# A change to a kernel

A Trainium2 kernel in Tile for eight cores. Each change is traced through the code before it is run; then its result is given, and at the end why.

## The inputs

From the reference program:

~~~python
kernel_name = 'mk_xattn_ffn_d1_seqx_r4_f427bd'
~~~

The reference program's inputs, by name, type and shape, before any split over the cores:

~~~text
x: bfloat16 [16, 128, 256]
ctx_1024: bfloat16 [16, 128, 256]
L0_xattn_wq: bfloat16 [256, 256]
L0_xattn_bq: bfloat16 [256]
L0_xattn_wk: bfloat16 [256, 256]
L0_xattn_bk: bfloat16 [256]
L0_xattn_wv: bfloat16 [256, 256]
L0_xattn_bv: bfloat16 [256]
L0_ffn_Wg: bfloat16 [256, 8]
L0_ffn_bg: bfloat16 [8]
L0_ffn_W1: bfloat16 [8, 256, 1024]
L0_ffn_b1: bfloat16 [8, 1024]
L0_ffn_W2: bfloat16 [8, 1024, 256]
L0_ffn_b2: bfloat16 [8, 256]
~~~

## The kernel

This version passes the check below.

~~~python
import contextlib
import itertools
import concourse.bass as bass
import concourse.tile as tile
from concourse import dve_ops
from concourse import mybir
from concourse.libnrt import (
    PhysicalAddress,
    get_dma_mask_from_physical,
    logical_to_physical_core_id,
)
F32 = mybir.dt.float32
BF16 = mybir.dt.bfloat16
I32 = mybir.dt.int32
U32 = mybir.dt.uint32
ALU = mybir.AluOpType
ACT = mybir.ActivationFunctionType
AX = mybir.AxisListType
ENG = mybir.EngineType
NE = 8
WIN = 256
def input_shard_spec():
    cores = ("core_a", "core_b", "hbm")
    return {"x": (cores, None, None), "ctx_1024": (cores, None, None)}
def kernel(tc, ins, outs):
    nc = tc.nc
    out = outs[0]
    x_d, ctx_d = ins["x"], ins["ctx_1024"]
    nosync = mybir.DependencyInfo(
        mybir.DependencyClass.NoSync, mybir.DependencyReason.DATA
    )
    def after(inst, dep):
        tc.add_manual_dep(inst.ins, dep.ins.name, nosync, reason="shape register")
    with contextlib.ExitStack() as st:
        cst = st.enter_context(tc.sbuf_pool(name="cst", bufs=1))
        wrk = st.enter_context(tc.sbuf_pool(name="wrk", bufs=1))
        st.enter_context(tc.manual_schedule(engines={ENG.PE, ENG.Activation, ENG.DVE}))
        def sb(shape, dt, name):
            return cst.tile(shape, dt, name=name)
        def tmp(shape, name, dt=F32):
            return wrk.tile(shape, dt, name=name)
        kpn = "(k p) n -> p k n"
        x_sb = sb([128, 2, 256], BF16, "x_sb")
        nc.sync.dma_start(x_sb[:], x_d[:, :, :].rearrange("b t d -> t b d"))
        c_sb = sb([128, 2, 256], BF16, "c_sb")
        nc.scalar.dma_start(c_sb[:], ctx_d[:, :, :].rearrange("b t d -> t b d"))
        wkn = sb([128, 2, 256], BF16, "wkn")
        nc.sync.dma_start(wkn[:], ins["L0_xattn_wk"][:, :].rearrange(kpn, p=128))
        wqn = sb([128, 2, 256], BF16, "wqn")
        nc.scalar.dma_start(wqn[:], ins["L0_xattn_wq"][:, :].rearrange(kpn, p=128))
        nc.scalar.preload_act_table(ACT.Exp)
        wv = sb([128, 2, 256], BF16, "wv")
        nc.sync.dma_start(wv[:], ins["L0_xattn_wv"][:, :].rearrange(kpn, p=128))
        bv_b = sb([128, 256], BF16, "bv_b")
        nc.sync.dma_start(bv_b[:], ins["L0_xattn_bv"][:].partition_broadcast(128))
        wg_bf = sb([128, 2, 8], BF16, "wg_bf")
        for k in range(2):
            nc.sync.dma_start(
                wg_bf[:, k, :],
                ins["L0_ffn_Wg"][:, :].rearrange("(g k q) n -> k g q n", g=4, k=2)[k],
            )
        bg_b = sb([128, 8], BF16, "bg_b")
        nc.sync.dma_start(bg_b[:], ins["L0_ffn_bg"][:].partition_broadcast(128))
        b1n = sb([128, 128], BF16, "b1n")
        nc.scalar.dma_start(
            b1n[0:64, :], ins["L0_ffn_b1"][:, :].rearrange("e (a p) -> (e a) p", p=128)
        )
        w1 = [sb([128, 2, 1024], BF16, f"w1_{e}") for e in range(NE)]
        w2 = [sb([128, 8, 256], BF16, f"w2_{e}") for e in range(NE)]
        for e in range(NE):
            nc.sync.dma_start(w1[e][:], ins["L0_ffn_W1"][e, :, :].rearrange(kpn, p=128))
        for e in range(NE):
            nc.sync.dma_start(w2[e][:], ins["L0_ffn_W2"][e, :, :].rearrange(kpn, p=128))
        ident = sb([128, 128], BF16, "ident")
        nc.gpsimd.memset(ident[:], 0.0)
        nc.gpsimd.affine_select(
            out=ident[:], in_=ident[:], compare_op=ALU.not_equal, fill=1.0, base=0,
            pattern=[[-1, 128]], channel_multiplier=1,
        )
        bqrow = sb([128, 16, 32], BF16, "bqrow")
        nc.vector.memset(bqrow[:], 0.0)
        nc.gpsimd.dma_start(
            bqrow[0:1, :, 0:16], ins["L0_xattn_bq"][:].rearrange("(o h d) -> o h d", o=1, d=16)
        )
        warm_w = sb([128, 512], BF16, "warm_w")
        nc.vector.memset(warm_w[:], 0.5)
        mhalf = sb([128, 2], F32, "mhalf")
        nc.gpsimd.memset(mhalf[:], -0.5)
        wk = sb([128, 2, 16, 32], BF16, "wk")
        wq = sb([128, 2, 16, 32], BF16, "wq")
        nc.vector.memset(wk[:], 0.0)
        nc.vector.memset(wq[:], 0.0)
        ones = sb([128, 128], BF16, "ones")
        nc.vector.memset(ones[:], 1.0)
        negm = [[sb([128, 4, 32], BF16, f"negm{b}{p}") for p in range(2)] for b in range(2)]
        for b in range(2):
            nc.vector.memset(negm[b][0][:], 0.0)
            nc.gpsimd.memset(negm[b][1][:], 0.0)
        kc = sb([1, 4], I32, "kc")
        for i, v in enumerate((1, WIN, 2, 4)):
            nc.gpsimd.memset(kc[0:1, i:i + 1], v)
        v_sb = sb([128, 2, 16, 17], BF16, "v_sb")
        nc.gpsimd.memset(v_sb[:, :, :, 16:17], 1.0)
        selm = sb([128, 4, 4], BF16, "selm")
        nc.gpsimd.memset(selm[:], 0.0)
        nc.gpsimd.affine_select(
            out=selm[:], in_=selm[:], compare_op=ALU.not_equal, fill=1.0, base=0,
            pattern=[[-32, 4], [-1, 4]], channel_multiplier=1,
        )
        x1 = sb([128, 2, 256], F32, "x1")
        cT = sb([128, 2, 256], BF16, "cT")
        xT = sb([128, 2, 256], BF16, "xT")
        kT = sb([128, 2, 4, 128], BF16, "kT")
        qT = sb([128, 2, 4, 128], BF16, "qT")
        xn = sb([128, 2, 256], BF16, "xn")
        mT = sb([128, 2, 128], BF16, "mT")
        pT = sb([128, 2, 4, 4, 128], BF16, "pT")
        x1T = sb([128, 2, 2, 128], F32, "x1T")
        x2 = sb([128, 2, 256], BF16, "x2")
        lg = sb([128, 2, 8], F32, "lg")
        mask = sb([128, 2, 8], F32, "mask")
        b1T = sb([128, 64], BF16, "b1T")
        m2 = sb([128, 2, 2, 8], BF16, "m2")
        rk = sb([128, 2, 8], F32, "rk")
        nb = sb([128, 2], F32, "nb")
        mx = sb([128, 2, 8], F32, "mx")
        mi = sb([128, 2, 8], U32, "mi")
        wgc = sb([128, 2, 8], F32, "wgc")
        hv = "p k (h d) -> p k h d"
        def bs(b):
            return slice(b * 128, (b + 1) * 128)
        def loads(ap, eng, lo, hi):
            _, vals = nc.values_load_multi_w_load_instructions(
                ap, engines=[eng], min_val=lo, max_val=hi,
                skip_runtime_bounds_check_because="token counts of 256 tokens",
            )
            return vals
        with tc.psum_pool(name="pa", bufs=1, reuse_waits="tile") as pa:
            def bank(i, dt=F32):
                n = 512 if dt == F32 else 1024
                return pa.tile([128, n], dt, name=f"bank{i}", tag=f"k{i}", bufs=1)
            def keep_busy(tile_, n, heads=16):
                for _ in range(n):
                    nc.tensor.matmul(
                        tile_[:, 0:heads * 32], lhsT=warm_w[:, 0:128], rhs=warm_w[:, 0:heads * 32],
                        start=True, stop=True,
                    )
            wb = bank(7)
            keep_busy(wb, 4)
            mva = sb([128, 2, 2], F32, "mva")
            rsa = sb([128, 2], F32, "rsa")
            s6 = [tmp([128, 6], f"as{b}") for b in range(2)]
            vea = tmp([128, 2], "vea")
            def stats(b):
                nc.vector.bn_aggr(mva[:, b, :], s6[b][:])
                nc.vector.tensor_scalar(
                    vea[:, b:b + 1], mva[:, b, 1:2], 1e-5, None, op0=ALU.add
                )
                return nc.gpsimd.tensor_tensor(
                    rsa[:, b:b + 1], vea[:, b:b + 1], mhalf[:, 0:1], op=ALU.pow
                )
            def normed(b):
                nc.vector.tensor_scalar(
                    xn[:, b, :], x_sb[:, b, :], mva[:, b, 0:1], rsa[:, b:b + 1],
                    op0=ALU.subtract, op1=ALU.mult,
                )
            nc.vector.bn_stats(s6[0][:], x_sb[:, 0, :])
            stats(0)
            nc.vector.tensor_copy(wk[:, :, :, 0:16], wkn[:].rearrange(hv, d=16))
            nc.vector.bn_stats(s6[1][:], x_sb[:, 1, :])
            normed(0)
            pow1 = stats(1)
            nc.vector.tensor_copy(wq[:, :, :, 0:16], wqn[:].rearrange(hv, d=16))
            def later(inst):
                after(inst, pow1)
            identf = sb([128, 128], F32, "identf")
            later(nc.gpsimd.tensor_copy(identf[:], ident[:]))
            xb = sb([128, 2, 256], F32, "xb")
            later(nc.gpsimd.tensor_tensor(
                xb[:], x_sb[:], bv_b[:, None, :].to_broadcast([128, 2, 256]), op=ALU.add
            ))
            utri = sb([128, 128], BF16, "utri")
            later(nc.gpsimd.memset(utri[:], 0.0))
            later(nc.gpsimd.affine_select(
                out=utri[:], in_=utri[:], compare_op=ALU.is_gt, fill=1.0, base=0,
                pattern=[[-1, 128]], channel_multiplier=1,
            ))
            iota = dict(allow_small_or_imprecise_dtypes=True)
            io8 = sb([128, 8], F32, "io8")
            later(nc.gpsimd.iota(io8[:], pattern=[[1, 8]], base=0, channel_multiplier=0, **iota))
            io1 = sb([128, 256], BF16, "io1")
            later(nc.gpsimd.iota(io1[:], pattern=[[1, 256]], base=1, channel_multiplier=0, **iota))
            pm = sb([128, 2, 8, 256], BF16, "pm")
            later(nc.gpsimd.memset(pm[:, 0, :, 128:256], 0.0))
            later(nc.gpsimd.memset(b1n[64:128, :], 0.0))
            ios = sb([128, 512], BF16, "ios")
            later(nc.gpsimd.iota(ios[:], pattern=[[1, 512]], base=-256, channel_multiplier=0, **iota))
            iot = sb([128, 2], F32, "iot")
            later(nc.gpsimd.iota(iot[:], pattern=[[128, 2]], base=1, channel_multiplier=1, **iota))
            tci = sb([128, 2, 2, 2], BF16, "tci")
            for i in range(2):
                later(nc.gpsimd.tensor_copy(tci[:, :, i, 0], iot[:]))
            cwb = sb([128, 2, 128], BF16, "cwb")
            later(nc.gpsimd.memset(cwb[:], 0.0))
            b2t = sb([128, 256], BF16, "b2t")
            later(nc.gpsimd.memset(b2t[:], 0.0))
            nc.gpsimd.dma_start(b2t[0:8, :], ins["L0_ffn_b2"][:, :])
            every = [sb([128, 2, 256], BF16, f"every{r}") for r in range(1, 8)]
            for b in range(2):
                tpc = bank(b, BF16)
                tpcv = tpc[:, 0:256].rearrange("p (k n) -> p k n", k=2)
                for k in range(2):
                    nc.tensor.transpose(tpcv[:, k, :], c_sb[:, b, k * 128:(k + 1) * 128], ident[:])
                nc.scalar.copy(cT[:, :, bs(b)], tpcv)
            def proj(w, g, k):
                return w[:, k, 4 * g:4 * g + 4, :].rearrange("p h d -> p (h d)")
            def keys(b, ps, groups):
                for g in groups:
                    for k in range(2):
                        nc.tensor.matmul(
                            ps[:, g * 128:(g + 1) * 128], lhsT=proj(wk, g, k), rhs=cT[:, k, bs(b)],
                            start=k == 0, stop=k == 1,
                        )
            def flip(b, i):
                tp = bank(i, BF16)
                for k in range(2):
                    nc.tensor.transpose(
                        tp[:, k * 128:(k + 1) * 128], xn[:, b, k * 128:(k + 1) * 128], ident[:]
                    )
                nc.vector.tensor_copy(
                    xT[:, :, bs(b)], tp[:, 0:256].rearrange("p (k n) -> p k n", k=2)
                )
            def queries(b, i):
                ps = bank(i)
                for g in range(4):
                    o = ps[:, g * 128:(g + 1) * 128]
                    nc.tensor.matmul(
                        o, lhsT=bqrow[:, 4 * g:4 * g + 4, :].rearrange("p h d -> p (h d)"),
                        rhs=ones[:], start=True, stop=False,
                    )
                    for k in range(2):
                        nc.tensor.matmul(
                            o, lhsT=proj(wq, g, k), rhs=xT[:, k, bs(b)], start=False, stop=k == 1
                        )
                nc.scalar.mul(qT[:, b, :, :], ps[:].rearrange("p (g n) -> p g n", g=4), 0.25)
            def scores(b, tags, warm=0):
                sbk = [bank(t) for t in tags]
                keep_busy(sbk[0], warm)
                for g in range(4):
                    for j in range(4):
                        r = slice(32 * j, 32 * j + 16)
                        nc.tensor.matmul(
                            sbk[j][:, g * 128:(g + 1) * 128], lhsT=qT[r, b, g, :], rhs=kT[r, b, g, :],
                            start=True, stop=True,
                        )
                return sbk
            def maxes(b, p, sbk):
                for j in (2 * p, 2 * p + 1):
                    nc.vector.tensor_reduce(
                        negm[b][p][:, j, 0:4], sbk[j][:].rearrange("p (g n) -> p g n", g=4),
                        axis=AX.X, op=ALU.max, negate=True,
                    )
            def flip_max(b, p, i, copy):
                tp = bank(i, BF16)
                nc.tensor.transpose(
                    tp[:, 0:128], negm[b][p][:].rearrange("p a c -> p (a c)"), ident[:]
                )
                r = slice(64 * p, 64 * p + 64)
                copy(mT[r, b, :], tp[r, 0:128])
            def shifted(b, p, tbk, groups):
                for g in groups:
                    for i in range(2):
                        j = 2 * p + i
                        r = slice(32 * j, 32 * j + 16)
                        rr = slice(32 * j, 32 * j + 32)
                        o = tbk[i][:, g * 128:(g + 1) * 128]
                        nc.tensor.matmul(
                            o, lhsT=selm[rr, j, g:g + 1].to_broadcast([32, 128]), rhs=mT[rr, b, :],
                            start=True, stop=False,
                        )
                        nc.tensor.matmul(
                            o, lhsT=kT[r, b, g, :], rhs=qT[r, b, g, :], start=False, stop=True
                        )
            def exp(b, p, i, tbk):
                nc.scalar.activation(
                    pT[:, b, 2 * p + i, :, :], tbk[i][:].rearrange("p (g n) -> p g n", g=4), ACT.Exp
                )
            def values(b, po, js):
                pov = po[:, 0:272].rearrange("p (h d) -> p h d", h=16)
                for j in js:
                    for g in range(4):
                        nc.tensor.matmul(
                            pov[:, 4 * g + j, :], lhsT=pT[:, b, j, g, :],
                            rhs=v_sb[:, b, 4 * g + j, :], start=True, stop=True,
                        )
                return pov.rearrange("p (g j) d -> p g j d", j=4)
            mvf = sb([128, 2, 2], F32, "mvf")
            rsf = sb([128, 2], F32, "rsf")
            at = [tmp([128, 4, 4, 16], f"at{b}") for b in range(2)]
            f6 = [tmp([128, 6 * (b + 1)], f"fs{b}") for b in range(2)]
            ve = [tmp([128, 1], f"fve{b}") for b in range(2)]
            rd = [tmp([128, 4, 4], f"rd{b}") for b in range(2)]
            def attended(b, pov, js):
                pv = pov[:, :, js, :]
                r = rd[b][:, :, js]
                yield nc.vector.reciprocal(r, pv[:, :, :, 16])
                n = js.stop - js.start
                a_ = at[b][:, :, js, :]
                yield nc.vector.tensor_tensor(
                    a_, pv[:, :, :, 0:16], r[:, :, :, None].to_broadcast([128, 4, n, 16]),
                    op=ALU.mult,
                )
                gj = "p (g j d) -> p g j d"
                yield nc.vector.tensor_tensor(
                    x1[:, b, 64 * js.start:64 * js.stop].rearrange(gj, g=4, j=n), a_,
                    xb[:, b, :].rearrange(gj, g=4, j=4)[:, :, js, :], op=ALU.add,
                )
            powf = {}
            def moments(b):
                if b == 0:
                    yield nc.vector.bn_stats(f6[b][:], x1[:, b, :])
                yield nc.vector.bn_aggr(mvf[:, b, :], f6[b][:])
                v = nc.vector.tensor_scalar(ve[b][:], mvf[:, b, 1:2], 1e-5, None, op0=ALU.add)
                powf[b] = nc.gpsimd.tensor_tensor(rsf[:, b:b + 1], ve[b][:], mhalf[:, 0:1], op=ALU.pow)
                yield v
            def gate_flip(b, k, ps):
                nc.tensor.transpose(ps, x1[:, b, 128 * k:128 * k + 128], identf[:])
            def gate_mm(b, gp_, ks):
                for k in ks:
                    nc.tensor.matmul(
                        gp_[:, 0:8], lhsT=x1T[:, b, k, :], rhs=wgc[:, k, :],
                        start=k == 0, stop=k == 1,
                    )
            def top2(b, gp_):
                yield nc.vector.scalar_tensor_tensor(
                    lg[:, b, :], in0=gp_[:, 0:8], scalar=rsf[:, b:b + 1], in1=bg_b[:],
                    op0=ALU.mult, op1=ALU.add,
                )
                yield nc.vector.max(mx[:, b, :], lg[:, b, :])
                yield nc.vector.max_index(mi[:, b, :], mx[:, b, :], lg[:, b, :])
                yield nc.vector.tensor_tensor(
                    m2[:, b, :, :], mi[:, b, 0:2][:, :, None].to_broadcast([128, 2, 8]),
                    io8[:, None, :].to_broadcast([128, 2, 8]), op=ALU.is_equal,
                )
                yield nc.vector.tensor_tensor(
                    mask[:, b, :], m2[:, b, 0, :], m2[:, b, 1, :], op=ALU.add
                )
            def pl(ap):
                return ap.rearrange("p (g k q) -> p k g q", k=2, g=4)
            def x1p(b):
                return x1[:, b, :].rearrange("p (k g q) -> p k g q", k=2, g=4)
            def norm2(b):
                nc.vector.scalar_tensor_tensor(
                    nb[:, b:b + 1], in0=mvf[:, b, 0:1], scalar=-1.0, in1=rsf[:, b:b + 1],
                    op0=ALU.mult, op1=ALU.mult,
                )
                nc.scalar.activation(
                    pl(x2[:, b, :]), x1p(b), ACT.Identity, bias=nb[:, b:b + 1],
                    scale=rsf[:, b:b + 1],
                )
            def rank(o, m, b, start, stop):
                for i in range(2):
                    nc.tensor.matmul(
                        o, lhsT=m[:], rhs=m2[:, b, i, :], start=start and i == 0,
                        stop=stop and i == 1,
                    )
            def run(*gens):
                gens = list(gens)
                while gens:
                    for g in list(gens):
                        if next(g, None) is None:
                            gens.remove(g)
            def windows(e):
                for b in range(2):
                    window(b, e)
            def window(b, e, raw=None):
                n = 128 * (b + 1)
                if raw is None:
                    nc.vector.tensor_scalar(
                        pm[:, b, e, 0:n], io1[:, 0:n], rk[:, b, e:e + 1], None, op0=ALU.is_equal
                    )
                else:
                    nc.vector.tensor_scalar(
                        pm[:, b, e, 0:n], io1[:, 0:n], raw[:, e:e + 1], mask[:, b, e:e + 1],
                        op0=ALU.is_equal, op1=ALU.mult,
                    )
            keep_busy(wb, 1)
            ps = bank(2)
            keys(0, ps, [0, 1])
            flip(0, 3)
            keys(0, ps, [2, 3])
            nc.scalar.copy(kT[:, 0, :, :], ps[:].rearrange("p (g n) -> p g n", g=4))
            normed(1)
            queries(0, 0)
            flip(1, 5)
            ps = bank(4)
            keys(1, ps, range(4))
            nc.scalar.copy(kT[:, 1, :, :], ps[:].rearrange("p (g n) -> p g n", g=4))
            vps = bank(6)
            def v_mm(b):
                for k in range(2):
                    nc.tensor.matmul(
                        vps[:, b * 256:(b + 1) * 256], lhsT=cT[:, k, bs(b)],
                        rhs=wv[:, k, :], start=k == 0, stop=k == 1,
                    )
            v_mm(0)
            s0 = scores(0, [2, 3, 5, 7])
            v_mm(1)
            nc.scalar.copy(
                v_sb[:, :, :, 0:16], vps[:].rearrange("p (b h d) -> p b h d", b=2, h=16)
            )
            queries(1, 1)
            maxes(0, 0, s0)
            maxes(0, 1, s0)
            keep_busy(bank(0), 1)
            flip_max(0, 0, 2, nc.scalar.copy)
            s1 = scores(1, [0, 4, 1, 6])
            maxes(1, 0, s1)
            maxes(1, 1, s1)
            t0a = [bank(2), bank(3)]
            shifted(0, 0, t0a, range(4))
            flip_max(0, 1, 5, nc.scalar.copy)
            wb = bank(7)
            keep_busy(wb, 1)
            exp(0, 0, 0, t0a)
            t0b = [bank(5), bank(7)]
            shifted(0, 1, t0b, range(4))
            exp(0, 0, 1, t0a)
            flip_max(1, 0, 0, nc.scalar.copy)
            wb = bank(4)
            keep_busy(wb, 2)
            po0 = bank(2)
            v0 = values(0, po0, [0])
            t1a = [bank(0), bank(4)]
            shifted(1, 0, t1a, range(4))
            for i in range(2):
                exp(0, 1, i, t0b)
            flip_max(1, 1, 1, nc.vector.tensor_copy)
            values(0, po0, [1])
            for i in range(2):
                exp(1, 0, i, t1a)
            po0b = bank(3)
            v0b = values(0, po0b, [2, 3])
            wgm = po0b[:, 504:512]
            for k in range(2):
                nc.tensor.matmul(
                    wgm, lhsT=ones[:], rhs=wg_bf[:, k, :], start=k == 0, stop=k == 1
                )
            t1b = [bank(1), bank(6)]
            shifted(1, 1, t1b, range(4))
            for i in range(2):
                exp(1, 1, i, t1b)
            nc.scalar.preload_act_table(ACT.Gelu_apprx_tanh)
            wb = bank(7)
            po1 = bank(5)
            v1 = values(1, po1, [0, 1])
            keep_busy(wb, 2)
            def centred():
                for k in range(2):
                    yield nc.vector.scalar_tensor_tensor(
                        wgc[:, k, :], in0=wgm, scalar=-1.0 / 256, in1=wg_bf[:, k, :],
                        op0=ALU.mult, op1=ALU.add,
                    )
            def stats1(k):
                return nc.vector.bn_stats(
                    f6[1][:, 6 * k:6 * k + 6], x1[:, 1, 128 * k:128 * k + 128]
                )
            run(attended(0, v0, slice(0, 2)))
            a0, a1 = attended(0, v0b, slice(2, 4)), attended(1, v1, slice(0, 2))
            for a_ in (a0, a0, a1, a0, a1, a1):
                next(a_)
            po1b = bank(0)
            v1b = values(1, po1b, [2])
            xp0 = bank(2)
            gate_flip(0, 0, xp0[:, 0:128])
            keep_busy(wb, 1)
            gate_flip(0, 1, xp0[:, 128:256])
            nc.scalar.copy(x1T[:, 0, :, :], xp0[:, 0:256].rearrange("p (k n) -> p k n", k=2))
            values(1, po1b, [3])
            mom0 = moments(0)
            att = attended(1, v1b, slice(2, 4))
            cen = centred()
            next(mom0)
            next(att)
            stats1(0)
            next(att)
            next(mom0)
            next(att)
            next(mom0)
            next(cen)
            stats1(1)
            next(cen)
            run(moments(1))
            xp1 = [bank(1), bank(6)]
            gate_flip(1, 0, xp1[0][:, 0:128])
            nc.scalar.copy(x1T[:, 1, 0, :], xp1[0][:, 0:128])
            keep_busy(wb, 4)
            gate_flip(1, 1, xp1[1][:, 0:128])
            nc.scalar.copy(x1T[:, 1, 1, :], xp1[1][:, 0:128])
            g0, g1 = bank(5), bank(2)
            gate_mm(1, g1, [0])
            gate_mm(0, g0, [0])
            gate_mm(1, g1, [1])
            gate_mm(0, g0, [1])
            keep_busy(wb, 4)
            t2, u2 = top2(0, g0), top2(1, g1)
            next(u2)
            next(t2)
            next(u2)
            next(t2)
            norm2(0)
            norm2(1)
            next(u2)
            next(t2)
            next(u2)
            next(t2)
            next(u2)
            next(t2)
            b1p = bank(0, BF16)
            nc.tensor.transpose(b1p[:, 0:128], b1n[:], ident[:])
            nc.scalar.copy(b1T[:], b1p[:, 0:64])
            one_pe = loads(kc[0:1, 0:1], ENG.PE, 1, 256)[0]
            one_x, win_x, two_x, four_x = loads(kc[0:1, :], ENG.Activation, 1, 256)
            rk0p = bank(6)
            rank(rk0p[:, 0:8], utri, 0, True, True)
            cntp = bank(3)
            rank(cntp[:, 0:8], ones, 0, True, False)
            rk1p = bank(4)
            rank(rk1p[:, 0:8], ones, 0, True, False)
            rank(cntp[:, 0:8], ones, 1, False, True)
            rank(rk1p[:, 0:8], utri, 1, False, True)
            ex = tmp([128, 2, 8], "ex")
            nc.vector.tensor_tensor(
                ex[:], lg[:], mx[:, :, 0:1].to_broadcast([128, 2, 8]), op=ALU.subtract
            )
            th = tmp([128, 2, 8], "th")
            nc.scalar.activation(th[:], ex[:], ACT.Tanh, scale=0.5)
            ci = sb([1, 16], I32, "ci")
            nc.vector.tensor_scalar(ci[0:1, 0:8], cntp[0:1, 0:8], 1.0, None, op0=ALU.max)
            window(0, 0, rk0p)
            window(1, 0, rk1p)
            nc.vector.tensor_tensor(rk[:, 0, :], rk0p[:, 0:8], mask[:, 0, :], op=ALU.mult)
            nc.vector.tensor_tensor(rk[:, 1, :], rk1p[:, 0:8], mask[:, 1, :], op=ALU.mult)
            window(0, 1)
            window(1, 1)
            cnt = sb([128, 8], F32, "cnt")
            nc.vector.tensor_copy(cnt[:], cntp[:, 0:8])
            windows(2)
        off = sb([128, 8], F32, "off")
        with tc.collective(
            replica_groups=[list(range(8))], shared_outs=[t[:] for t in every], sems=7
        ) as cc, tc.psum_pool(name="pf", bufs=1, reuse_waits="tile") as pf:
            h = [sb([128, 8, WIN], BF16, f"h{e}") for e in range(NE)]
            xe = [sb([128, 2, WIN], BF16, f"xe{e}") for e in range(NE)]
            ys = [sb([128, 512 + WIN], BF16, f"ys{i}") for i in range(2)]
            yl = [sb([128, 512 + WIN], BF16, f"yl{i}") for i in range(2)]
            last = slice(256, 512)
            yps = [pf.tile([128, 2, WIN], F32, name=f"yps{i}", tag=f"yp{i}", bufs=1) for i in range(2)]
            pe_sh = [nc.tensor.shape_register(e) for e in range(NE)]
            pe_bc = [nc.tensor.shape_register(8 + e) for e in range(NE)]
            ac_x = [nc.scalar.shape_register(e) for e in range(NE)]
            ac_h = [nc.scalar.shape_register(8 + e) for e in range(NE)]
            dv_h = [nc.vector.shape_register(e) for e in range(NE)]
            dv_b = [nc.vector.shape_register(8 + e) for e in range(NE)]
            hb = [sb([128, 8, WIN], F32, f"hb{i}") for i in range(2)]
            mv_pe, mv_x, mv_dv = [], [], {}
            cnt_pe = list(loads(ci[0:1, 0:2], ENG.PE, 1, 256))
            cnt_act = list(loads(ci[0:1, 0:2], ENG.Activation, 1, 256))
            late = range(3, NE - 1)
            def dve_shapes(e):
                m = nc.vector.move_shape(
                    [dv_h[e], dv_b[e], dv_h[e + 1], dv_b[e + 1]],
                    [
                        [(1, cnt_dve[e]), (WIN, 4)], [(0, cnt_dve[e]), (1, 4)],
                        [(1, cnt_dve[e + 1]), (WIN, 4)], [(0, cnt_dve[e + 1]), (1, 4)],
                    ],
                )
                mv_dv[e] = mv_dv[e + 1] = m
            def set_shapes(e):
                m = nc.tensor.move_shape(
                    [pe_sh[e], pe_bc[e], pe_sh[e + 1], pe_bc[e + 1]],
                    [
                        [(one_pe, cnt_pe[e])], [(0, cnt_pe[e])],
                        [(one_pe, cnt_pe[e + 1])], [(0, cnt_pe[e + 1])],
                    ],
                )
                mv_pe.extend([m, m])
                m = nc.scalar.move_shape(
                    [ac_x[e], ac_h[e], ac_x[e + 1], ac_h[e + 1]],
                    [
                        [(one_x, cnt_act[e]), (win_x, two_x)], [(one_x, cnt_act[e]), (win_x, four_x)],
                        [(one_x, cnt_act[e + 1]), (win_x, two_x)],
                        [(one_x, cnt_act[e + 1]), (win_x, four_x)],
                    ],
                )
                mv_x.extend([m, m])
            def gather(e):
                xg = pf.tile([128, 2, WIN], F32, name="xg", tag="one", bufs=2)
                for dk in range(2):
                    for b in range(2):
                        m = nc.tensor.matmul(
                            xg[:, dk, :].shape_from_register(pe_sh[e]),
                            lhsT=x2[:, b, dk * 128:(dk + 1) * 128],
                            rhs=pm[:, b, e, :].shape_from_register(pe_sh[e]),
                            start=b == 0, stop=b == 1,
                        )
                        after(m, mv_pe[e])
                a = nc.scalar.activation(
                    xe[e][:].shape_from_register(ac_x[e]), xg[:].shape_from_register(ac_x[e]), ACT.Copy
                )
                after(a, mv_x[e])
            def gelu(e, lo, src):
                a = nc.scalar.activation(
                    h[e][:, lo:lo + 4, :].shape_from_register(ac_h[e]),
                    src.shape_from_register(ac_h[e]), ACT.Gelu_apprx_tanh,
                )
                after(a, mv_x[e])
            def layer1(e):
                for hf in range(2):
                    hp = pf.tile([128, 4, WIN], F32, name="hp", tag="two", bufs=2)
                    lo = 4 * hf
                    for i in range(4):
                        fb = lo + i
                        row = e * 8 + fb
                        if e not in late:
                            m = nc.tensor.matmul(
                                hp[:, i, :].shape_from_register(pe_sh[e]), lhsT=b1n[:],
                                rhs=ident[:, row:row + 1].to_broadcast([128, WIN])
                                .shape_from_register(pe_bc[e]),
                                start=True, stop=False,
                            )
                            after(m, mv_pe[e])
                        for k in range(2):
                            m = nc.tensor.matmul(
                                hp[:, i, :].shape_from_register(pe_sh[e]),
                                lhsT=w1[e][:, k, fb * 128:(fb + 1) * 128],
                                rhs=xe[e][:, k, :].shape_from_register(pe_sh[e]),
                                start=e in late and k == 0, stop=k == 1,
                            )
                            after(m, mv_pe[e])
                    if e not in late:
                        gelu(e, lo, hp[:])
                        continue
                    r0 = 8 * e + lo
                    c = nc.vector.custom_op(
                        dve_ops.TENSOR_ADD_SAT,
                        out=hb[e % 2][:, lo:lo + 4, :].shape_from_register(dv_h[e]),
                        in0=hp[:].shape_from_register(dv_h[e]),
                        in1=b1T[:, r0:r0 + 4][:, :, None].to_broadcast([128, 4, WIN])
                        .shape_from_register(dv_b[e]),
                        s0=3.0e38, s1=-3.0e38,
                    )
                    after(c, mv_dv[e])
                    gelu(e, lo, hb[e % 2][:, lo:lo + 4, :])
            def y_of(e, db):
                return yps[db][:, e % 2, :] if e < NE - 1 else y7[db][:]
            def layer2(e):
                for db in range(2):
                    for fb in range(8):
                        m = nc.tensor.matmul(
                            y_of(e, db).shape_from_register(pe_sh[e]),
                            lhsT=w2[e][:, fb, db * 128:(db + 1) * 128],
                            rhs=h[e][:, fb, :].shape_from_register(pe_sh[e]),
                            start=fb == 0, stop=fb == 7,
                        )
                        after(m, mv_pe[e])
                if e < 2:
                    nc.scalar.copy(ys[0][:, bass.ds(off_act[e], WIN)], y_of(e, 0))
                else:
                    nc.vector.tensor_copy(
                        (ys, yl)[e == NE - 1][0][:, bass.ds(off_dve[e], WIN)], y_of(e, 0)
                    )
            def layer2_out(e):
                nc.scalar.copy((ys, yl)[e == NE - 1][1][:, bass.ds(off_act[e], WIN)], y_of(e, 1))
            V = nc.vector
            cw = sb([128, 2, 8], F32, "cw")
            ps_ = tmp([128, 2, 8], "posm")
            ph, pt = tmp([128, 2], "ph"), tmp([128, 2], "pt")
            pc = tmp([128, 2, 2], "pc")
            phl = sb([128, 2, 2, 512], BF16, "phl")
            dx = tmp([128, 2, 8], "dx")
            zs, es, rdn = tmp([128, 2], "zs"), tmp([128, 2], "es"), tmp([128, 2], "rdn")
            em, ch = tmp([128, 2, 8], "em"), tmp([128, 2, 8], "ch")
            chs, cts = tmp([128, 2], "chs"), tmp([128, 2], "cts")
            cum = tmp([128, 8], "cum")
            def wide(ap):
                return ap[:, :, None].to_broadcast([128, 2, 8])
            def one_hots(b, i):
                V.tensor_scalar(
                    phl[:, b, i, :], ios[:], pc[:, b, i:i + 1], None, op0=ALU.is_equal
                )
            xh = sb([128, 256], BF16, "xh")
            xl = sb([128, 256], BF16, "xl")
            after(nc.gpsimd.tensor_copy(pl(xh[:]), x1p(1)), powf[1])
            nc.gpsimd.tensor_tensor(pl(xl[:]), x1p(1), pl(xh[:]), op=ALU.subtract)
            set_shapes(0)
            gather(0)
            gather(1)
            for i in range(2):
                nc.tensor.matmul(
                    yps[i][:].rearrange("p a n -> p (a n)"), lhsT=ident[:],
                    rhs=warm_w[:], start=True, stop=True,
                )
            cnt_pe += loads(ci[0:1, 2:8], ENG.PE, 1, 256)
            cnt_act += loads(ci[0:1, 2:8], ENG.Activation, 1, 256)
            V.tensor_tensor_scan(cum[:], ones[:, 0:8], cnt[:], 0.0, op0=ALU.mult, op1=ALU.add)
            V.tensor_scalar(dx[:], th[:], -1.0, 1.0, op0=ALU.mult, op1=ALU.add)
            V.tensor_tensor(off[:], cum[:], cnt[:], op=ALU.subtract)
            windows(3)
            V.tensor_copy(ci[0:1, 8:16], off[0:1, :])
            V.reciprocal(dx[:], dx[:])
            V.tensor_tensor(
                ps_[:], rk[:], off[:, None, :].to_broadcast([128, 2, 8]), op=ALU.add
            )
            windows(4)
            layer1(0)
            set_shapes(2)
            gather(2)
            off_act = loads(ci[0:1, 8:16], ENG.Activation, 0, 512)
            V.scalar_tensor_tensor(
                ex[:], in0=th[:], scalar=1.0, in1=dx[:], op0=ALU.add, op1=ALU.mult
            )
            V.tensor_tensor(ps_[:], ps_[:], mask[:], op=ALU.mult)
            windows(5)
            off_dve = (None, None) + tuple(loads(ci[0:1, 10:16], ENG.DVE, 0, 512))
            cnt_dve = (None,) * 3 + tuple(loads(ci[0:1, 3:8], ENG.DVE, 1, 256))
            V.tensor_reduce(zs[:], ex[:], axis=AX.X, op=ALU.add)
            V.tensor_reduce(ph[:], ps_[:], axis=AX.X, op=ALU.max)
            V.tensor_tensor(em[:], ex[:], mask[:], op=ALU.mult)
            V.tensor_reduce(pt[:], ps_[:], axis=AX.X, op=ALU.add)
            V.tensor_scalar(pc[:, :, 0], ph[:], -257.0, None, op0=ALU.add)
            V.tensor_reduce(es[:], em[:], axis=AX.X, op=ALU.add)
            V.scalar_tensor_tensor(
                pc[:, :, 1], in0=pt[:], scalar=-257.0, in1=ph[:], op0=ALU.add, op1=ALU.subtract
            )
            windows(6)
            layer1(1)
            set_shapes(4)
            gather(3)
            layer2(0)
            layer2_out(0)
            V.scalar_tensor_tensor(
                es[:], in0=zs[:], scalar=1e-8, in1=es[:], op0=ALU.mult, op1=ALU.add
            )
            V.tensor_tensor(ch[:], ps_[:], wide(ph), op=ALU.is_equal)
            windows(7)
            V.reciprocal(rdn[:], es[:])
            one_hots(0, 0)
            V.tensor_tensor(cw[:], em[:], wide(rdn), op=ALU.mult)
            one_hots(0, 1)
            V.tensor_tensor(ch[:], ch[:], cw[:], op=ALU.mult)
            V.tensor_reduce(cts[:], cw[:], axis=AX.X, op=ALU.add)
            V.tensor_reduce(chs[:], ch[:], axis=AX.X, op=ALU.add)
            nc.gpsimd.tensor_copy(cwb[:, :, 0:8], cw[:])
            layer1(2)
            set_shapes(6)
            gather(4)
            layer2(1)
            layer2_out(1)
            one_hots(1, 0)
            V.tensor_copy(tci[:, :, 0, 1], chs[:])
            one_hots(1, 1)
            V.tensor_tensor(tci[:, :, 1, 1], cts[:], chs[:], op=ALU.subtract)
            dve_shapes(3)
            layer1(3)
            gather(5)
            tcp = pf.tile([128, 4, 2], F32, name="tcp", tag="one", bufs=2)
            for s in range(4):
                n = 0
                for b in range(2):
                    for i in range(2):
                        nc.tensor.matmul(
                            tcp[:, s, :], lhsT=phl[:, b, i, s * 128:(s + 1) * 128],
                            rhs=tci[:, b, i, :], start=n == 0, stop=n == 3,
                        )
                        n += 1
            tcs = sb([128, 4, 2], F32, "tcs")
            nc.vector.tensor_copy(tcs[:], tcp[:])
            layer2(2)
            layer2_out(2)
            cTp = pf.tile([128, 2, 128], BF16, name="cTp", tag="one", bufs=2)
            for b in range(2):
                nc.tensor.transpose(cTp[:, b, :], cwb[:, b, :], ident[:])
            cwT = sb([128, 2, 128], BF16, "cwT")
            nc.scalar.copy(cwT[:], cTp[:])
            layer1(4)
            gather(6)
            layer2(3)
            layer2_out(3)
            dve_shapes(5)
            layer1(5)
            gather(7)
            layer2(4)
            layer2_out(4)
            sm = sb([128, 4, 256], BF16, "sm")
            def weights(s):
                nc.vector.tensor_scalar(
                    sm[:, s, :], io1[:], tcs[:, s, 0:1], tcs[:, s, 1:2],
                    op0=ALU.is_equal, op1=ALU.mult,
                )
            layer1(6)
            layer2(5)
            layer2_out(5)
            weights(0)
            weights(1)
            weights(2)
            layer1(7)
            layer2(6)
            layer2_out(6)
            weights(3)
            nc.vector.tensor_copy(yl[0][:, last], ys[0][:, last])
            nc.vector.tensor_copy(yl[1][:, last], ys[1][:, last])
            y7 = [pf.tile([128, WIN], F32, name=f"y7{db}", tag="one", bufs=2) for db in range(2)]
            for db in range(2):
                nc.tensor.matmul(
                    y7[db][:], lhsT=ident[:], rhs=warm_w[:, 0:WIN], start=True, stop=True
                )
            layer2(7)
            layer2_out(7)
            o_sb = [sb([128, 256], BF16, f"o_sb{b}") for b in range(2)]
            acc = [pf.tile([128, 256], F32, name=f"acc{b}", tag=f"yp{b}", bufs=1) for b in range(2)]
            ysl = sb([128, 4, 256], BF16, "ysl")
            def put(b, lhsT, rhs, start=False, stop=False):
                nc.tensor.matmul(acc[b][:], lhsT=lhsT, rhs=rhs, start=start, stop=stop)
            def slots(t, tiles):
                for i, s in enumerate(tiles):
                    for db in range(2):
                        nc.tensor.transpose(
                            t[:, i, db, :], (ys, yl)[s > 1][db][:, s * 128:(s + 1) * 128], ident[:]
                        )
            def combine(b, tiles, stop=False):
                for s in tiles:
                    put(b, sm[:, s, b * 128:(b + 1) * 128], ysl[:, s, :], stop=stop and s == tiles[-1])
            tp = pf.tile([128, 2, 2, 128], BF16, name="tp", tag="two", bufs=2)
            slots(tp, [0, 1])
            nc.vector.tensor_copy(
                ysl[:, 0:2, :].rearrange("p s (d n) -> p s d n", d=2), tp[:]
            )
            for b in range(2):
                put(b, cwT[:, b, :], b2t[:], start=True)
            put(1, ident[:], xh[:])
            put(1, ident[:], xl[:])
            for s in (2, 3):
                tp = pf.tile(
                    [128, 2, 2, 128], BF16, name="tp", tag="two" if s == 2 else "one", bufs=2
                )
                slots(tp, [s])
                (nc.vector.tensor_copy if s == 3 else nc.scalar.copy)(
                    ysl[:, s, :].rearrange("p (d n) -> p d n", d=2), tp[:, 0, :, :]
                )
            combine(0, [0, 1])
            combine(1, [0, 1])
            combine(0, [2, 3], stop=True)
            combine(1, [2, 3], stop=True)
            ov = out[:, :, :].rearrange("(r b) t d -> b t r d", b=2)
            nc.vector.tensor_tensor(pl(o_sb[0][:]), pl(acc[0][:]), x1p(0), op=ALU.add)
            nc.scalar.copy(o_sb[1][:], acc[1][:])
            for arm in tc.SwitchCoreId([ENG.Pool, ENG.SP, ENG.Activation]):
                rank = arm.logical % 8
                root = logical_to_physical_core_id(
                    arm.logical - rank, arm.node_id_4, trn_type="TRN2"
                )
                me = arm.pa.phys
                if rank == 0:
                    cc.wait_entry_barrier(synchronizes=[t[:] for t in every])
                    for b in range(2):
                        nc.sync.dma_start(ov[b, :, 0, :], o_sb[b][:])
                    for r in range(1, 8):
                        p = logical_to_physical_core_id(
                            arm.logical + r, arm.node_id_4, trn_type="TRN2"
                        )
                        inc = bin(get_dma_mask_from_physical(p, root)).count("1")
                        t = every[r - 1]
                        cc.wait_inc(cc.sems[r - 1], 2 * inc, acquire=[t[:]])
                        q = (nc.gpsimd, nc.sync, nc.scalar)[r % 3]
                        q.dma_start(ov[:, :, r, :].rearrange("b t d -> t b d"), t[:])
                else:
                    pa_ = PhysicalAddress.from_phys(root, node_id=arm.node_id_4)
                    for b in range(2):
                        cc.remote_dma(
                            every[rank - 1][:, b, :], o_sb[b][:], remote_sem=cc.sems[rank - 1],
                            pid=pa_.pnc, routing_id=pa_.rid,
                            dma_engine_mask=get_dma_mask_from_physical(me, root),
                        )
~~~

## The check

Each version is built for the chip and then run in the instruction-level simulator with its race detector on. The run must end, and the outputs must be finite and agree with the reference within bounds. A version can fail by a data race, a semaphore race, a deadlock, NaN or inf, wrong values, a read of memory that it has not written, or a refusal by the build. The simulator fills memory that was never written with NaN and refuses most reads of bytes that still belong to an earlier tile. Tile gives a tile its slot at its first write; tiles of one tag take their slots in the order in which the code first writes them, while other ready work may be reordered; a deadlock over slots is found when the kernel is built. The race detector takes semaphore waits and drains, with what follows from them, as order. Queue order serves between TensorE's matmuls and transposes, except in the row-tile case below; on another engine it does not order a compute instruction's write after an earlier compute instruction's read, whatever the distance. It also counts as data races, when nothing orders them, two engines on one PSUM bank and 32-partition quadrant, reads included; two matmuls from different row tiles of one tiling mode into one bank and quadrant; and two Pool instructions in which different Q7 cores both read or both write the same 16 partitions, the cores being counted from each operand's start partition. A wait on an engine's compute instruction covers its earlier compute instructions. Most reads of SBUF or PSUM bytes last written under another tensor's name are refused, padding included.

## Change 1, to the kernel above

~~~diff
--- before.py
+++ after.py
@@ -120,6 +120,7 @@
         lg = sb([128, 2, 8], F32, "lg")
         mask = sb([128, 2, 8], F32, "mask")
         b1T = sb([128, 64], BF16, "b1T")
+        b2T = sb([128, 16], F32, "b2T")
         m2 = sb([128, 2, 2, 8], BF16, "m2")
         rk = sb([128, 2, 8], F32, "rk")
         nb = sb([128, 2], F32, "nb")
@@ -200,11 +201,9 @@
             tci = sb([128, 2, 2, 2], BF16, "tci")
             for i in range(2):
                 later(nc.gpsimd.tensor_copy(tci[:, :, i, 0], iot[:]))
-            cwb = sb([128, 2, 128], BF16, "cwb")
-            later(nc.gpsimd.memset(cwb[:], 0.0))
-            b2t = sb([128, 256], BF16, "b2t")
-            later(nc.gpsimd.memset(b2t[:], 0.0))
-            nc.gpsimd.dma_start(b2t[0:8, :], ins["L0_ffn_b2"][:, :])
+            nc.gpsimd.dma_start(
+                b1n[64:80, :], ins["L0_ffn_b2"][:, :].rearrange("e (a p) -> (e a) p", p=128)
+            )
             every = [sb([128, 2, 256], BF16, f"every{r}") for r in range(1, 8)]
             for b in range(2):
                 tpc = bank(b, BF16)
@@ -519,6 +518,7 @@
             b1p = bank(0, BF16)
             nc.tensor.transpose(b1p[:, 0:128], b1n[:], ident[:])
             nc.scalar.copy(b1T[:], b1p[:, 0:64])
+            nc.scalar.copy(b2T[:], b1p[:, 64:80])
             one_pe = loads(kc[0:1, 0:1], ENG.PE, 1, 256)[0]
             one_x, win_x, two_x, four_x = loads(kc[0:1, :], ENG.Activation, 1, 256)
             rk0p = bank(6)
@@ -664,14 +664,22 @@
                             start=fb == 0, stop=fb == 7,
                         )
                         after(m, mv_pe[e])
+                o = (ys, yl)[e == NE - 1][0]
                 if e < 2:
-                    nc.scalar.copy(ys[0][:, bass.ds(off_act[e], WIN)], y_of(e, 0))
+                    nc.scalar.activation(
+                        o[:, bass.ds(off_act[e], WIN)], y_of(e, 0), ACT.Identity,
+                        bias=b2T[:, 2 * e:2 * e + 1],
+                    )
                 else:
-                    nc.vector.tensor_copy(
-                        (ys, yl)[e == NE - 1][0][:, bass.ds(off_dve[e], WIN)], y_of(e, 0)
+                    nc.vector.tensor_scalar(
+                        o[:, bass.ds(off_dve[e], WIN)], y_of(e, 0), b2T[:, 2 * e:2 * e + 1], None,
+                        op0=ALU.add,
                     )
             def layer2_out(e):
-                nc.scalar.copy((ys, yl)[e == NE - 1][1][:, bass.ds(off_act[e], WIN)], y_of(e, 1))
+                nc.scalar.activation(
+                    (ys, yl)[e == NE - 1][1][:, bass.ds(off_act[e], WIN)], y_of(e, 1), ACT.Identity,
+                    bias=b2T[:, 2 * e + 1:2 * e + 2],
+                )
             V = nc.vector
             cw = sb([128, 2, 8], F32, "cw")
             ps_ = tmp([128, 2, 8], "posm")
@@ -689,18 +697,9 @@
                 V.tensor_scalar(
                     phl[:, b, i, :], ios[:], pc[:, b, i:i + 1], None, op0=ALU.is_equal
                 )
-            xh = sb([128, 256], BF16, "xh")
-            xl = sb([128, 256], BF16, "xl")
-            after(nc.gpsimd.tensor_copy(pl(xh[:]), x1p(1)), powf[1])
-            nc.gpsimd.tensor_tensor(pl(xl[:]), x1p(1), pl(xh[:]), op=ALU.subtract)
             set_shapes(0)
             gather(0)
             gather(1)
-            for i in range(2):
-                nc.tensor.matmul(
-                    yps[i][:].rearrange("p a n -> p (a n)"), lhsT=ident[:],
-                    rhs=warm_w[:], start=True, stop=True,
-                )
             cnt_pe += loads(ci[0:1, 2:8], ENG.PE, 1, 256)
             cnt_act += loads(ci[0:1, 2:8], ENG.Activation, 1, 256)
             V.tensor_tensor_scan(cum[:], ones[:, 0:8], cnt[:], 0.0, op0=ALU.mult, op1=ALU.add)
@@ -751,7 +750,6 @@
             V.tensor_tensor(ch[:], ch[:], cw[:], op=ALU.mult)
             V.tensor_reduce(cts[:], cw[:], axis=AX.X, op=ALU.add)
             V.tensor_reduce(chs[:], ch[:], axis=AX.X, op=ALU.add)
-            nc.gpsimd.tensor_copy(cwb[:, :, 0:8], cw[:])
             layer1(2)
             set_shapes(6)
             gather(4)
@@ -778,11 +776,6 @@
             nc.vector.tensor_copy(tcs[:], tcp[:])
             layer2(2)
             layer2_out(2)
-            cTp = pf.tile([128, 2, 128], BF16, name="cTp", tag="one", bufs=2)
-            for b in range(2):
-                nc.tensor.transpose(cTp[:, b, :], cwb[:, b, :], ident[:])
-            cwT = sb([128, 2, 128], BF16, "cwT")
-            nc.scalar.copy(cwT[:], cTp[:])
             layer1(4)
             gather(6)
             layer2(3)
@@ -811,10 +804,6 @@
             nc.vector.tensor_copy(yl[0][:, last], ys[0][:, last])
             nc.vector.tensor_copy(yl[1][:, last], ys[1][:, last])
             y7 = [pf.tile([128, WIN], F32, name=f"y7{db}", tag="one", bufs=2) for db in range(2)]
-            for db in range(2):
-                nc.tensor.matmul(
-                    y7[db][:], lhsT=ident[:], rhs=warm_w[:, 0:WIN], start=True, stop=True
-                )
             layer2(7)
             layer2_out(7)
             o_sb = [sb([128, 256], BF16, f"o_sb{b}") for b in range(2)]
@@ -828,18 +817,16 @@
                         nc.tensor.transpose(
                             t[:, i, db, :], (ys, yl)[s > 1][db][:, s * 128:(s + 1) * 128], ident[:]
                         )
-            def combine(b, tiles, stop=False):
+            def combine(b, tiles):
                 for s in tiles:
-                    put(b, sm[:, s, b * 128:(b + 1) * 128], ysl[:, s, :], stop=stop and s == tiles[-1])
+                    put(
+                        b, sm[:, s, b * 128:(b + 1) * 128], ysl[:, s, :], start=s == 0, stop=s == 3
+                    )
             tp = pf.tile([128, 2, 2, 128], BF16, name="tp", tag="two", bufs=2)
             slots(tp, [0, 1])
             nc.vector.tensor_copy(
                 ysl[:, 0:2, :].rearrange("p s (d n) -> p s d n", d=2), tp[:]
             )
-            for b in range(2):
-                put(b, cwT[:, b, :], b2t[:], start=True)
-            put(1, ident[:], xh[:])
-            put(1, ident[:], xl[:])
             for s in (2, 3):
                 tp = pf.tile(
                     [128, 2, 2, 128], BF16, name="tp", tag="two" if s == 2 else "one", bufs=2
@@ -850,11 +837,11 @@
                 )
             combine(0, [0, 1])
             combine(1, [0, 1])
-            combine(0, [2, 3], stop=True)
-            combine(1, [2, 3], stop=True)
+            combine(0, [2, 3])
+            combine(1, [2, 3])
             ov = out[:, :, :].rearrange("(r b) t d -> b t r d", b=2)
-            nc.vector.tensor_tensor(pl(o_sb[0][:]), pl(acc[0][:]), x1p(0), op=ALU.add)
-            nc.scalar.copy(o_sb[1][:], acc[1][:])
+            for b in range(2):
+                nc.vector.tensor_tensor(pl(o_sb[b][:]), pl(acc[b][:]), x1p(b), op=ALU.add)
             for arm in tc.SwitchCoreId([ENG.Pool, ENG.SP, ENG.Activation]):
                 rank = arm.logical % 8
                 root = logical_to_physical_core_id(
~~~

### Trace

1. Hunks in order.
 - New `b2T` [128,16] F32 in pool `cst`.
 - `cwb` and `b2t` go, with their memsets and the `b2t` DMA. A Pool DMA writes `b1n[64:80,:]` from b2.
 - A second scalar copy reads `b1p[:, 64:80]` (bank 0) into `b2T`.
 - `layer2` and `layer2_out`: the plain copies from `y_of(e, db)` become bias adds with `b2T` columns.
 - `xh` and `xl` go, and so do the two matmuls that filled `yps[0]` and `yps[1]` from `warm_w`.
 - The Pool copy of `cw` into `cwb` goes.
 - `cTp` (tag "one") and `cwT` go.
 - The two matmuls that filled `y7` from `warm_w` go.
 - `combine` now sets start at s == 0 and stop at s == 3. The `put` calls for `cwT`, `xh` and `xl` go.
 - Both `o_sb[b]` become DVE adds of `acc[b]` and `x1`.

2. `b1n` rows. `b1n[0:64]` comes from the b1 DMA, `b1n[64:128]` from `nc.gpsimd.memset(b1n[64:128, :], 0.0)`, and rows 64:80 then from the new DMA. The DMA follows the memset in the code and overlaps it, so Tile adds the wait. Source b2 [8,256] viewed as `(e a) p` with p=128 has 16 rows of 128, matching the 16 partitions. Row 64+2e+a holds b2[e, 128a : 128a+128]. Rows 80:128 stay zero. No unwritten byte enters the transpose.

3. Does a nonzero row 64:80 disturb `layer1`? It uses `lhsT=b1n[:]` with `rhs=ident[:, row:row + 1]` and row = 8e+fb ≤ 23 for e ≤ 2 and 63 for e=7. The selected identity column is zero in rows 64:80, so only finite b2 values times zero are added. This closes on `row = e * 8 + fb`.

4. `b2T`. After the transpose, column 64+c of `b1p` holds row 64+c of `b1n`. `b2T[:, 2e+db]` therefore holds b2[e, 128db+p] on partition p. `layer2` for half db puts output feature 128db+p on partition p through `w2[e][:, fb, db * 128:(db + 1) * 128]`. For e=0 that is columns 0 and 1, for e=4 columns 8 and 9, for e=7 columns 14 and 15. The transpose writes 128 bf16 columns, so 64:80 is written under `b1p`. ScalarE may read bf16 PSUM at an aligned address. The F32 output is a [128,16] SBUF tile, and a [128,1] slice of it is a legal pointer operand for an activation bias and for `tensor_scalar`.

5. Meaning. Each pair's row becomes y + b2, and `sm` multiplies it by the routing weight, so the weighted bias sum equals the removed `cwT` product with `b2t`. The residual for b=1 formerly entered through `xh` and `xl`, and now enters through `x1p(1)` in F32. `pl` views `acc` and `o_sb` in the same order as for b=0. The algebra holds.

6. Accumulation in `acc[b]`. The order is `combine(0,[0,1])`, `combine(1,[0,1])`, then [2,3] for each. s=0 has start=True, s=1 and s=2 neither, s=3 stop=True. `acc0` and `acc1` are separate banks (tags yp0, yp1), so one start cannot clear the other's bits. All 256 columns are written by each `put`.

7. Pool tag "one". The removed `cTp` shortens the sequence to xg(0..5), tcp, xg(6), xg(7), y7[0], y7[1], tp(s=3). Each is still read before a slot is needed again two tiles later. y7[0] takes the slot two back, after the scalar copy of its `xg`, and y7[1] takes the slot of xg(7), read by its Copy before `layer1(7)`. No cycle arises from this.

8. The removed matmuls into `yps`. They wrote all 512 columns of `yps[i][:].rearrange("p a n -> p (a n)")`. Which other line writes `yps` before it is read? Only `layer2`, through `y_of(e, db).shape_from_register(pe_sh[e])`. That register was set by `move_shape` to `[(one_pe, cnt_pe[e])]`, that is, step 1 and a count equal to the tokens of expert e. `cnt_pe` comes from `ci`, which is the count matrix row clipped below at 1.

9. Numbers for step 8. There are 256 tokens and top 2 of 8 experts, so the counts sum to 512 and average 64. With 64 tokens for expert 0, the eight fb matmuls write `yps[0][:, 0, 0:64]` and nothing in columns 64:256. `first_mm` clears bits, not data, as the Trainium skill's PSUM page states, so the other columns are not written by the start flag either.

10. The reader. For e=0: `nc.scalar.activation(o[:, bass.ds(off_act[e], WIN)], y_of(e, 0), ACT.Identity, ...)`. `y_of(0, 0)` is `yps[0][:, 0, :]`, all WIN=256 columns with no shape register. It reads columns 64:256, which no instruction has written under the name `yps0`. Does an earlier `layer2` cover them? None precedes `layer2(0)`. For e=1 the half `yps[0][:, 1, :]` is likewise fresh.

11. What lies in those bytes? Pool `pf` needs one bank each for yp0 and yp1, two for tag "one" (2 KiB per partition each), and two times two for tag "two": 1+1+2+4 = 8 banks, all of PSUM. Pool `pa` also used all eight, tags k0 to k7. So the yps banks hold data of `pa` tiles, such as scores or warm-up products. The bytes are therefore not NaN but last written under another name, and the check refuses such a read.

12. Could the read be excused because the surplus columns are later overwritten in `ys`? Expert e+1 writes its window at its own offset, over the surplus, so the values themselves would not reach the output. The refusal concerns the read itself, so it stands. Could expert 0 hold 256 tokens? Then the first half would be full, but the remaining seven experts would share 256 slots, and at most one more could be full. At least one of the sixteen reads would still meet a fresh remainder: expert 1's half needs 256 too, and `y7` needs 256 for expert 7.

13. `y7`. The same holds: `layer2(7)` writes only the count, and the readers take `y7[db][:]` in full. The slots last held `xg` tiles. This is a second instance, met later.

14. Could anything fail sooner? `xg`, `xe`, `hp` and `h` are written and read through the same shape registers, with no change. SBUF shrinks by `cwb`, `b2t`, `xh`, `xl` and `cwT` and grows by 64 bytes per partition. Every new scalar operand is F32 [128,1]. `ACT.Identity` was already used in `norm2` after the Gelu table load. The removed Pool copy leaves `cwb` without readers, and `powf` keeps its own use as `rsf`. No build refusal or race appears in the printed lines.

15. Weighing. The bias arithmetic is sound. The certain fault is the full-width read of `yps[0][:, 0, :]` after `layer2(0)`, in which only the first count columns were written now that the `warm_w` fill is gone. It holds on every schedule and precedes the `y7` instance. The forecast is a refused read of bytes that belong to earlier tiles.

Verdict before the run: it reads memory that it has not written, or goes out of bounds (chance of passing: 4 in 100).

### Result

The version read memory that it had not written, or went out of bounds.

~~~text
concourse.bass_interp.WorkerFailure: Worker process crashed during simulation: 1 (exit code 1), 2 (exit code 1), 3 (exit code 1), 4 (exit code 1), 5 (exit code 1), 6 (exit code 1), 7 (exit code 1), 8 (exit code 1)
Worker 1 raised RuntimeError: Attempt to read data for psum tensor yps0_673 (id: 48) accessed memory that's potentially conflicting with
- bank7_517 (line 142, id: 36)
(The other workers' errors are in this exception's `raised`, and on stderr.)
~~~

## Trying a fix

Steps 8 to 11 and 13 found this. The message names the read tile `yps0_673` and the earlier tile `bank7_517`, whose bytes lie under columns beyond the count. The full-width reads need every column written first, so both deleted `warm_w` fills, for `yps` and `y7`, must return.

~~~diff
--- before.py
+++ after.py
@@ -701,4 +701,9 @@
             gather(0)
             gather(1)
+            for i in range(2):
+                nc.tensor.matmul(
+                    yps[i][:].rearrange("p a n -> p (a n)"), lhsT=ident[:],
+                    rhs=warm_w[:], start=True, stop=True,
+                )
             cnt_pe += loads(ci[0:1, 2:8], ENG.PE, 1, 256)
             cnt_act += loads(ci[0:1, 2:8], ENG.Activation, 1, 256)
@@ -805,4 +810,8 @@
             nc.vector.tensor_copy(yl[1][:, last], ys[1][:, last])
             y7 = [pf.tile([128, WIN], F32, name=f"y7{db}", tag="one", bufs=2) for db in range(2)]
+            for db in range(2):
+                nc.tensor.matmul(
+                    y7[db][:], lhsT=ident[:], rhs=warm_w[:, 0:WIN], start=True, stop=True
+                )
             layer2(7)
             layer2_out(7)
~~~

All 512 columns of each `yps` bank and all 256 of each `y7` tile are written before `layer2` overwrites the counted ones, so the bias adds read finite data of their own tiles. PSUM stays at eight banks, and tag "one" keeps its order without `cTp`. The remaining risk is a second fault in the bias adds with a register-held output offset, or rounding of y + b2 to bf16; both look small. Chance of passing: 90 in 100.

The patched version passed the check.

The run confirms that full fills of `yps` and `y7` clear the refusal; no run tested the `y7` fill alone, and the patched version was not run on a chip. The patch only quiets the check: what the fills write is never used, as before. It gives up the change's removal of these four matmuls and keeps the rest.

## Why change 1 failed

The rule, from the check, is that most reads of bytes last written under another tensor's name are refused. Before the change, the four `warm_w` matmuls gave every column of both tile pairs an owner.

On a chip. By the code a chip would not be harmed (not run there). The next expert's window starts where the current count ends and overwrites the surplus. Expert 7's surplus starts at 512, beyond the slots transposed. Only the checker objects.

The trace in hindsight. Steps 8 to 11 decided it, and step 13 found the second instance, `y7`, which the printed error does not show. The patched version fills both.

Step 14 is false three times. "The removed Pool copy leaves `cwb` without readers": that copy wrote `cwb`, its readers were the removed transposes into `cTp`, and the tile itself is gone. "`powf` keeps its own use as `rsf`": `powf` holds the Pool instructions, and its only reader, `after(..., powf[1])`, was removed; `rsf` is their output. "Written and read through the same shape registers": `xg`, for one, is written through `pe_sh[e]` and read through `ac_x[e]`, separate registers set from the same counts in `ci`. None of the three bears on the failure.

To carry over. When a change removes dummy matmuls that fill a PSUM tile, compare the width of every remaining write, shape registers included, with the width of each read of that tile. A matmul's start flag clears bits, not data, so it does not make the other columns written.
